# A change to a kernel

A Trainium2 kernel in Tile for eight cores. Each change is traced through the code before it is run; then its result is given, and at the end why.

## The inputs

From the reference program:

~~~python
kernel_name = 'mk_flamingo_gated_d2_seqx_r8_c36bc8'
~~~

The reference program's inputs, by name, type and shape, before any split over the cores:

~~~text
x: bfloat16 [8, 56, 128]
ctx_1024: bfloat16 [8, 1500, 128]
g_xattn: bfloat16 [2]
g_ffn: bfloat16 [2]
L0_xattn_Wq: bfloat16 [128, 128]
L0_xattn_bq: bfloat16 [128]
L0_xattn_Wk: bfloat16 [128, 128]
L0_xattn_bk: bfloat16 [128]
L0_xattn_Wv: bfloat16 [128, 128]
L0_xattn_bv: bfloat16 [128]
L0_xattn_Wo: bfloat16 [128, 128]
L0_xattn_bo: bfloat16 [128]
L0_ffn_Wr: bfloat16 [128, 8]
L0_ffn_W1: bfloat16 [8, 128, 512]
L0_ffn_b1: bfloat16 [8, 512]
L0_ffn_W2: bfloat16 [8, 512, 128]
L0_ffn_b2: bfloat16 [8, 128]
L1_xattn_Wk: bfloat16 [128, 128]
L1_xattn_Wv: bfloat16 [128, 128]
L1_xattn_bv: bfloat16 [128]
L1_xattn_Wq: bfloat16 [128, 128]
L1_xattn_bq: bfloat16 [128]
L1_xattn_Wo: bfloat16 [128, 128]
L1_xattn_bo: bfloat16 [128]
L1_ffn_w1: bfloat16 [512, 128]
L1_ffn_conv_w: bfloat16 [512, 1, 3]
L1_ffn_conv_b: bfloat16 [512]
L1_ffn_w2: bfloat16 [128, 512]
~~~

## The kernel

This version passes the check below. Parts that the changes do not touch are left out, as marked.

~~~python
import numpy as np
import ml_dtypes
import concourse.bass as bass
import concourse.tile as tile
from concourse import mybir
F32 = mybir.dt.float32
BF = mybir.dt.bfloat16
F16 = mybir.dt.float16
ALU = mybir.AluOpType
ACT = mybir.ActivationFunctionType
AX = mybir.AxisListType
S = 56
D = 128
H = 16
E = 8
NT = 12
KT = 125
NK = 1500
EPS = 1e-5
MAGIC = 12582912.0
LNEXP = "natural_log_exp_and_others"
def input_shard_spec():
    b = ("core_a", "core_b", "hbm")
    return {"x": (b, None, None), "ctx_1024": (b, None, None)}
def kernel(tc, ins, outs):
    nc = tc.nc
    V, A, G, T = nc.vector, nc.scalar, nc.gpsimd, nc.tensor
    out = outs[0]
    p = np.arange(128)
    cb = np.zeros((128, 128 + 448), np.float32)
    cb[:, 0:128] = np.arange(128)[None, :]
    diag = np.full((128, E, S), 99.0, np.float32)
    for t in range(S):
        diag[t, :, t] = np.arange(E)
    cb[:, 128:] = diag.reshape(128, -1)
    const_b = nc.inline_tensor(cb.astype(ml_dtypes.bfloat16), "const_b")
    with (
        tc.sbuf_pool(name="w", bufs=1) as wp,
        tc.sbuf_pool(name="s", bufs=1) as sp,
# ... lines 40 to 49 stand in the diff
        psc = psc_cm.__enter__()
        sched = tc.manual_schedule()
        sched.__enter__()
        x_sb = W("x_sb", [S, D])
        ctx = W("ctx", [KT, NT, D])
        ctx_d = ins["ctx_1024"][0].rearrange("(p t) d -> p t d", t=NT)
        wq, wk, wv, wo = (W("w" + n, [D, D]) for n in "qkvo")
        cB = W("cB", [128, 576])
        dma = nc.sync.dma_start
        dma(out=x_sb[:], in_=ins["x"][0])
        dma(out=ctx[:, 0:2, :], in_=ctx_d[:, 0:2, :])
        dma(out=wk[:], in_=ins["L0_xattn_Wk"][:, :])
        dma(out=wq[:], in_=ins["L0_xattn_Wq"][:, :])
        dma(out=ctx[:, 2:6, :], in_=ctx_d[:, 2:6, :])
        dma(out=wv[:], in_=ins["L0_xattn_Wv"][:, :])
        dma(out=ctx[:, 6:12, :], in_=ctx_d[:, 6:12, :])
        dma(out=wo[:], in_=ins["L0_xattn_Wo"][:, :])
        wr = W("wr", [D, E])
        dma(out=wr[:], in_=ins["L0_ffn_Wr"][:, :])
        lwk, lwv, lwq, lwo = (W("l" + n, [D, D]) for n in ("wk", "wv", "wq", "wo"))
        f1 = W("f1", [128, 4, D])
        f2 = W("f2", [D, 512])
        cw = W("cw", [128, 4, 3])
        dma(out=f1[:], in_=ins["L1_ffn_w1"].rearrange("(p c) d -> p c d", c=4))
        dma(out=f2[:], in_=ins["L1_ffn_w2"][:, :])
        dma(out=cw[:], in_=ins["L1_ffn_conv_w"].rearrange("(p c) o k -> p c (o k)", c=4))
        for t_, k_ in ((lwk, "Wk"), (lwq, "Wq"), (lwo, "Wo"), (lwv, "Wv")):
            dma(out=t_[:], in_=ins["L1_xattn_" + k_][:, :])
        dma(out=cB[:], in_=const_b[:, :])
        w1 = W("w1", [D, E, 512])
        w2 = W("w2", [128, E, 4, D])
        w1d = ins["L0_ffn_W1"].rearrange("e d f -> d e f")
        w2d = ins["L0_ffn_W2"].rearrange("e (p c) d -> p e c d", c=4)
        for i in range(4):
            dma(out=w1[:, 2 * i:2 * i + 2], in_=w1d[:, 2 * i:2 * i + 2])
        for i in range(4):
            dma(out=w2[:, 2 * i:2 * i + 2], in_=w2d[:, 2 * i:2 * i + 2])
        row_list = [
            ("bq", "L0_xattn_bq", 128), ("gx", "g_xattn", 2), ("gf", "g_ffn", 2), ("bv", "L0_xattn_bv", 128),
            ("bo", "L0_xattn_bo", 128), ("bv1", "L1_xattn_bv", 128), ("bq1", "L1_xattn_bq", 128),
            ("bo1", "L1_xattn_bo", 128), ("cvb", "L1_ffn_conv_b", 512),
        ]
        rows = W("rows", [1, sum(n for _, _, n in row_list)])
        ro = {}
        off = 0
        for nm_, key, n in row_list:
            ro[nm_] = (off, n, key)
            off += n
        def row(nm_):
            o, n, _ = ro[nm_]
            return rows[0:1, o:o + n]
        def load_row(nm_, eng=G):
            eng.dma_start(out=row(nm_), in_=ins[ro[nm_][2]][:].unsqueeze(0))
        ones_b = W("ones_b", [128, 128])
        V.memset(ones_b[:], 1.0)
        zero_b = W("zero_b", [128, 128])
        V.memset(zero_b[:], 0.0)
        bank = pacc.tile([128, 512], F32, name="bank")
        def warm(*ns):
            jk = mps("junk", [128, 512])
            for n in ns:
                T.matmul(jk[:, 0:n], zero_b[:], ones_b[:, 0:1].to_broadcast([128, n]), start=True, stop=True)
        warm(*([256] * 10))
        epsc = W("epsc", [128, 1], F32)
        V.memset(epsc[:], EPS)
        ctxT = W("ctxT", [D, 1504])
        V.memset(ctxT[:, NK:1504], 0.0)
        kT = W("kT", [D, 1504])
        V.memset(kT[:, NK:1504], 0.0)
        vvX = W("vvX", [KT, NT, 576])
        onX = W("onX", [KT, 576])
        V.memset(vvX[:, 0:4], 0.0)
        V.memset(onX[:], 0.0)
        V.memset(onX[:].rearrange("p (i x) -> p i x", x=144)[:, :, 0:128]
                 .rearrange("p i (j y) -> p i j y", y=32)[:, :, :, 0:8], 1.0)
        idb_t = W("idb", [128, 128])
        G.affine_select(out=idb_t[:], in_=ones_b[:], pattern=[[-1, 128]], compare_op=ALU.is_equal,
                        fill=0.0, base=0, channel_multiplier=1)
        idb = idb_t[:]
        load_row("bq")
        hm0 = W("hm0", [128, H])
        G.affine_select(out=hm0[:], in_=ones_b[:, 0:H], pattern=[[-8, H]],
                        compare_op=ALU.is_ge, fill=0.0, base=0, channel_multiplier=1)
        hm1 = W("hm1", [128, H])
        G.affine_select(out=hm1[:], in_=hm0[:], pattern=[[8, H]],
                        compare_op=ALU.is_ge, fill=0.0, base=7, channel_multiplier=-1)
        hmask = W("hmask", [128, 8, S])
        for hh in range(2):
            G.tensor_copy(hmask[64 * hh:64 * hh + 64],
                          hm1[64 * hh:64 * hh + 64, 8 * hh:8 * hh + 8].unsqueeze(2).to_broadcast([64, 8, S]))
        for nm_ in ("gx", "gf", "bv", "bo", "bq1"):
            load_row(nm_)
        G.memset(vvX[:, 4:6].bitcast(F32), 0.0)
        G.memset(vvX[:, 6:12].bitcast(F32), 0.0)
        for nm_ in ("bv1", "bo1", "cvb"):
            load_row(nm_)
        idf_t = W("idf", [128, 128], F32)
        G.tensor_copy(idf_t[:], idb)
        idf = idf_t[:]
        ones_f = W("ones_f", [128, 128], F32)
        G.memset(ones_f[:], 1.0)
        b1 = W("b1", [128, 512])
        b2 = W("b2", [128, D])
        G.memset(b1[:], 0.0)
        G.memset(b2[:], 0.0)
        G.dma_start(out=b1[0:E, :], in_=ins["L0_ffn_b1"][:, :])
        G.dma_start(out=b2[0:E, :], in_=ins["L0_ffn_b2"][:, :])
        cmat = W("cmat", [128, 128])
        G.tensor_scalar(cmat[:], idb, -1.0 / D, None, ALU.add)
        oh = W("oh", [S, 128])
        G.memset(oh[:], 0.0)
        ohs = W("ohs", [S, 128])
        G.memset(ohs[:], 0.0)
        idh = W("idh", [S, S], F16)
        G.tensor_copy(idh[:], idb[0:S, 0:S])
        xqT = W("xqT", [D, 58], BF)
        G.memset(xqT[:], 0.0)
        xc3 = W("xc3", [S, 129], F32)
        G.memset(xc3[:, 128:129], float(1e-5 * np.sqrt(EPS)))
        am2 = W("am2", [S, 3], F32)
        G.memset(am2[:, 2:3], 1e-5)
        m15 = W("m15", [128, 1], F32)
        G.memset(m15[:], -1536.0)
        cvb = W("cvb_r", [1, 4, 128])
        G.tensor_copy(cvb[:], row("cvb").rearrange("o (p c) -> o c p", c=4))
        A.preload_act_table_set(LNEXP)
        def rstd(name, src, scale):
            l = st(name + "_ln", [S, 1])
            A.activation(l[:], src, ACT.Ln, bias=epsc[0:S], scale=scale)
            r = st(name + "_r", [S, 1])
            A.activation(r[:], l[:], ACT.Exp, scale=-0.5)
            return r
        def stats(name, ap):
            b6 = st(name + "_b6", [S, 6])
            V.bn_stats(b6[:], ap)
            mv = st(name + "_mv", [S, 2])
            V.bn_aggr(mv[:], b6[:])
            return mv
        CK = [(0, 2), (2, 4), (6, 4), (10, 2)]
        def ctx_t(c):
            t0, n = CK[c]
            cps = mps("ctxT_ps", [128, 4, 128], BF)
            for j in range(n):
                T.transpose(cps[:, j, 0:KT], ctx[:, t0 + j, :], idb[0:KT, 0:KT])
            return cps
        def ctx_ev(c, cps, cp):
            t0, n = CK[c]
            cp(ctxT[:, KT * t0:KT * (t0 + n)].rearrange("p (j k) -> p j k", j=n), cps[:, 0:n, 0:KT])
        def k_proj(c):
            t0, n = CK[c]
            kps = mps("k_ps", [128, 500])
            T.matmul(kps[:, 0:KT * n], wk[:], ctxT[:, KT * t0:KT * (t0 + n)], start=True, stop=True)
            return kps
        def k_ev(c, kps, cp):
            t0, n = CK[c]
            cp(kT[:, KT * t0:KT * (t0 + n)], kps[:, 0:KT * n])
        def v_proj(c):
            t0, n = CK[c]
            vps = mps("v_ps", [128, 4, 128])
            for j in range(n):
                t = t0 + j
                T.matmul(vps[:, j, :], ctxT[:, KT * t:KT * t + 128], wv[:], start=True, stop=True)
            for j in range(n):
                dst = (vvX[:, t0 + j, :].rearrange("p (i x) -> p i x", x=144)[:, :, 0:128]
                       .rearrange("p i (j y) -> p i j y", y=32)[:, :, :, 0:8])
                V.tensor_copy(dst, vps[0:KT, j, :].rearrange("p (j i y) -> p i j y", j=4, i=4))
        mv = stats("l1", x_sb[:])
        r0 = rstd("l1", mv[:, 1:2], 1.0)
        cps = ctx_t(0)
        ctx_ev(0, cps, A.copy)
        warm(256, 256, 128)
        xh = st("xh", [S, D], BF)
        V.tensor_scalar_sub(xh[:], x_sb[:], mv[:, 0:1])
        Dr0 = st("Dr0", [S, S], BF)
        V.tensor_scalar_mul(Dr0[:], idb[0:S, 0:S], r0[:])
        xhT_ps = mps("xhT_ps", [128, S])
        T.matmul(xhT_ps[:], xh[:], Dr0[:], start=True, stop=True)
        kps = k_proj(0)
        k_ev(0, kps, A.copy)
        xhT = st("xhT", [D, S], BF)
        V.tensor_copy(xhT[:], xhT_ps[:])
        qT_ps = mps("qT_ps", [128, S])
        T.matmul(qT_ps[:], row("bq"), ones_b[0:1, 0:S], start=True, stop=False)
        T.matmul(qT_ps[:], wq[:], xhT[:], start=False, stop=True)
        qblk = st("qblk", [D, 8, S], BF)
        V.tensor_tensor(qblk[:], qT_ps[:].unsqueeze(1).to_broadcast([D, 8, S]), hmask[:], op=ALU.mult)
        cps = ctx_t(1)
        ctx_ev(1, cps, A.copy)
        sc_t = {}
        pT_t = {}
        acc = bank[:, 0:2 * S].rearrange("p (w s) -> p w s", w=2)
        SC0 = float(1.0 / np.sqrt(8.0))
        def scores(t):
            sc = psc.tile([128, 2, 512], F32, name="sc", tag="sc")
            n = KT if t == 1 else 128
            for hh in range(2):
                T.matmul(sc[0:n, hh, 0:448], kT[64 * hh:64 * hh + 64, KT * t:KT * t + n], qblk[64 * hh:64 * hh + 64],
                         start=True, stop=True, tile_position=(64 * hh, 0))
            sc_t[t] = sc
        def expo(t, split=False):
            pT = wp.tile([KT, H * S], BF, name="pT", tag="pT", bufs=5)
            if split:
                for hh in range(2):
                    A.activation(pT[:, 448 * hh:448 * hh + 448], sc_t[t][0:KT, hh, 0:448], ACT.Exp, scale=SC0)
            else:
                A.activation(pT[:].rearrange("p (a b) -> p a b", a=2), sc_t[t][0:KT, :, 0:448], ACT.Exp, scale=SC0)
            pT_t[t] = pT
        def pv(t):
            pT = pT_t[t]
            for w in range(2):
                for i in range(4):
                    for j in range(4):
                        lw = (vvX[:, t, :] if w == 0 else onX[:])[:, 136 * i + 32 * j:136 * i + 32 * j + 32]
                        h = 4 * j + i
                        T.matmul(acc[32 * j:32 * j + 32, w], lw, pT[:, S * h:S * h + S],
                                 start=(t == 0 and w == 0 and i == 0), stop=(t == NT - 1 and i == 3),
                                 tile_position=(0, 32 * j), skip_group_check=True)
# ... lines 267 to 275 left out
        def pair(n):
# ... lines 277 to 279 left out
            pv(2 * n)
            pv(2 * n + 1)
# ... lines 282 to 290 left out
        pair(1)
        kps = k_proj(3)
        k_ev(3, kps, V.tensor_copy)
        v_proj(2)
        asum = W("asum", [128, 2], F32)
        V.tensor_reduce(asum[:, 0:1], f1[:].rearrange("p c d -> p (c d)"), AX.X, ALU.add, apply_absolute_value=True)
        pair(2)
        v_proj(3)
        tg_ps = mps("tg_ps", [128, 4])
        o = ro["gx"][0]
        T.matmul(tg_ps[:], ones_b[0:1, :], rows[0:1, o:o + 4], start=True, stop=True)
        tg = W("tg", [128, 4], F32)
        A.activation(tg[:], tg_ps[:], ACT.Exp, scale=2.0)
        V.tensor_reduce(asum[:, 1:2], f2[:], AX.X, ALU.add, apply_absolute_value=True)
        V.tensor_scalar_add(tg[:], tg[:], 1.0)
        V.reciprocal(tg[:], tg[:])
        V.tensor_scalar(tg[:], tg[:], -2.0, 1.0, ALU.mult, ALU.add)
        bc2_ps = mps("bc2_ps", [128, 2])
        for i, n_ in enumerate(("bv", "bq1")):
            T.matmul(bc2_ps[:, i:i + 1], row(n_), ones_b[0:1, 0:1], start=True, stop=True)
        pair(3)
        am_ps = mps("am_ps", [128, 2])
        T.matmul(am_ps[:], ones_f[:], asum[:], start=True, stop=True)
        bc2 = W("bc2", [128, 2])
        V.tensor_copy(bc2[:], bc2_ps[:])
        bvb = W("bvb", [128, 2, S])
        V.tensor_copy(bvb[:, 0, :], bc2[:, 0:1].to_broadcast([128, S]))
        am = W("am", [128, 2], F32)
        V.tensor_scalar(am[:], am_ps[:], 1.0 / 65536.0, 1e-5, ALU.mult, ALU.max)
        c0_ps = mps("c0_ps", [S, 128])
        T.matmul(c0_ps[:], bvb[:, 0, :], wo[:], start=True, stop=False)
        T.matmul(c0_ps[:], ones_b[0:1, 0:S], row("bo"), start=False, stop=True)
        wrs_ps = mps("wrs_ps", [128, E])
        T.matmul(wrs_ps[:], ones_b[:], wr[:], start=True, stop=True)
        ws = W("ws", [128, 2], F32)
        V.reciprocal(ws[:], am[:])
        woX = W("woX", [D, 256])
        G.tensor_copy(woX[:, 0:128], wo[:])
        wst = W("wst", [D, 6], F32)
        V.bn_stats(wst[:], wo[:])
        wst2 = W("wst2", [D, 2], F32)
        V.bn_aggr(wst2[:], wst[:])
        def ternary(name, src, k):
            a = W(name + "_a", [128, 512])
            b = W(name + "_b", [128, 512])
            V.tensor_scalar(a[:], src, ws[:, k:k + 1], 0.5, ALU.mult, ALU.is_gt)
            V.tensor_scalar(b[:], src, ws[:, k:k + 1], -0.5, ALU.mult, ALU.is_lt)
            t_ = W(name + "_t", [128, 512])
            V.tensor_tensor(t_[:], a[:], b[:], op=ALU.subtract)
            return t_
        t1 = ternary("t1", f1[:].rearrange("p c d -> p (c d)"), 0)
        cwf = W("cwf", [128, 4, 3], F32)
        V.tensor_scalar(cwf[:], cw[:], am[:, 0:1], 1.0 / 127.0, ALU.mult, ALU.mult)
        V.tensor_scalar_sub(woX[:, 128:256], wo[:], wst2[:, 0:1])
        tks = []
        for k in range(3):
            tk = W("tk%d" % k, [128, 4, D])
            G.tensor_tensor(tk[:], t1[:].rearrange("p (c d) -> p c d", c=4),
                            cwf[:, :, k:k + 1].to_broadcast([128, 4, D]), op=ALU.mult)
            tks.append(tk)
        pair(4)
        xr = W("xr", [S, 2, D], F32)
        V.scalar_tensor_tensor(xr[:, 0, :], c0_ps[:], tg[0:S, 0:1], x_sb[:], ALU.mult, ALU.add)
        xmv = stats("xr", xr[:, 0, :])
        wrc = W("wrc", [D, E], F32)
        V.scalar_tensor_tensor(wrc[:], wrs_ps[:], -1.0 / D, wr[:], ALU.mult, ALU.add)
        V.tensor_scalar_sub(xr[:, 1, :], xr[:, 0, :], xmv[:, 0:1])
        xrT_ps = mps("xrT_ps", [128, S])
        T.transpose(xrT_ps[:], xr[:, 0, :], idf[0:S, 0:S])
        xrT = W("xrT", [D, S], F32)
        bqk_ps = mps("bqk_ps", [128, 1])
        T.matmul(bqk_ps[:], lwk[:], bc2[:, 1:2], start=True, stop=True)
        V.tensor_copy(xrT[:], xrT_ps[:])
        bqk = W("bqk", [D, S])
        V.tensor_copy(bqk[:], bqk_ps[:].to_broadcast([D, S]))
        fsc = W("fsc", [128, 1], F32)
        V.tensor_scalar_mul(fsc[:], am[:, 1:2], tg[:, 3:4])
        pair(5)
        psc_cm.__exit__(None, None, None)
        pt_cm = tc.psum_pool(name="pt", bufs=4, reuse_waits="tile")
# ... lines 371 to 612 stand in the diff
        with tc.collective(replica_groups=[list(range(8))], shared_outs=[every[:]], sems=1) as cc:
            (recv,) = cc.sems
            cc.remote_dma_broadcast_einops(every[:], xo[:], remote_sem=recv, repeat="R p f -> S p R f")
            cc.wait_inc(recv, 16, acquire=[every[:]])
        nc.sync.dma_start(out=out.rearrange("b s d -> s b d"), in_=every[:])
~~~

## The check

Each version is built for the chip and then run in the instruction-level simulator with its race detector on. The run must end, and the outputs must be finite and agree with the reference within bounds. A version can fail by a data race, a semaphore race, a deadlock, NaN or inf, wrong values, a read of memory that it has not written, or a refusal by the build. The simulator fills memory that was never written with NaN and refuses most reads of bytes that still belong to an earlier tile. Tile gives a tile its slot at its first write; tiles of one tag take their slots in the order in which the code first writes them, while other ready work may be reordered; a deadlock over slots is found when the kernel is built.

## Change 1, to the kernel above

~~~diff
--- before.py
+++ after.py
@@ -40,10 +40,14 @@
         tc.psum_pool(name="pacc", bufs=1) as pacc,
         tc.psum_pool(name="pm", bufs=3) as pm,
     ):
+        kept = {}
+        sfx = [""]
         def W(name, shape, dt=BF):
-            return wp.tile(shape, dt, name=name)
+            if name not in kept:
+                kept[name] = wp.tile(shape, dt, name=name)
+            return kept[name]
         def st(name, shape, dt=F32):
-            return sp.tile(shape, dt, name=name)
+            return sp.tile(shape, dt, name=name + sfx[0])
         def mps(name, shape, dt=F32):
             return pm.tile(shape, dt, name=name, tag="m")
         psc_cm = tc.psum_pool(name="psc", bufs=2)
@@ -371,242 +375,326 @@
         pt = pt_cm.__enter__()
         def tps(name, shape):
             return pt.tile(shape, F32, name=name, tag="t")
-        rec = st("rec", [128, S])
-        V.reciprocal(rec[:], acc[:, 1, :])
-        nm = st("nm", [128, S], BF)
-        V.tensor_tensor(nm[:], acc[:, 0, :], rec[:], op=ALU.mult)
-        M_ps = mps("M_ps", [128, 128])
-        T.matmul(M_ps[:], lwq[:], lwk[:], start=True, stop=True)
-        Mb = W("Mb", [D, D])
-        A.copy(Mb[:], M_ps[:])
-        woT_ps = mps("woT_ps", [128, 128], BF)
-        T.transpose(woT_ps[:], lwo[:], idb)
-        lwoT = W("lwoT", [D, D])
-        A.copy(lwoT[:], woT_ps[:])
-        w1k = W("w1k", [D, 3, 4, 128])
-        def w1k_build(k):
-            wps = mps("w1k_ps", [128, 4, 128], BF)
+        tot = W("tot", [1, 1], mybir.dt.int32)
+        xo = W("xo", [S, D])
+        def neg_max_row(name, mx3, n):
+            mx = st(name + "_m", [n, 1], BF)
+            V.tensor_reduce(mx[:], mx3[:], AX.X, ALU.max)
+            r_ps = bank[0:1, 384:384 + n]
+            T.matmul(r_ps, mx[:], idb[0:n, 0:n], start=True, stop=True)
+            r = st(name, [1, n], BF)
+            V.tensor_scalar_mul(r[:], r_ps, -1.0)
+            return r[:]
+        def tail(safe):
+            rec = st("rec", [128, S])
+            V.reciprocal(rec[:], acc[:, 1, :])
+            if not safe:
+                cl0 = st("cl0", [128, S])
+                G.tensor_scalar(cl0[:], rec[:], 1e-25, 1e25, ALU.max, ALU.min)
+                ok0 = st("ok0", [128, S], BF)
+                G.tensor_tensor(cl0[:], cl0[:], rec[:], op=ALU.subtract)
+                G.tensor_scalar(ok0[:], cl0[:], 0.0, None, ALU.is_equal)
+            nm = st("nm", [128, S], BF)
+            V.tensor_tensor(nm[:], acc[:, 0, :], rec[:], op=ALU.mult)
+            if not safe:
+                M_ps = mps("M_ps", [128, 128])
+                T.matmul(M_ps[:], lwq[:], lwk[:], start=True, stop=True)
+                Mb = W("Mb", [D, D])
+                A.copy(Mb[:], M_ps[:])
+                woT_ps = mps("woT_ps", [128, 128], BF)
+                T.transpose(woT_ps[:], lwo[:], idb)
+                lwoT = W("lwoT", [D, D])
+                A.copy(lwoT[:], woT_ps[:])
+            w1k = W("w1k", [D, 3, 4, 128])
+            def w1k_build(k):
+                wps = mps("w1k_ps", [128, 4, 128], BF)
+                for c in range(4):
+                    T.transpose(wps[:, c, :], tks[k][:, c, :], idb)
+                V.tensor_copy(w1k[:, k], wps[:])
+            if not safe:
+                w1k_build(0)
+            x1T_ps = tps("x1T_ps", [128, S])
+            T.matmul(x1T_ps[:], woX[:, 0:128], nm[:], start=True, stop=True)
+            x1_ps = tps("x1_ps", [S, 128])
+            T.matmul(x1_ps[:], nm[:], woX[:, 128:256], start=True, stop=True)
+            x1T = st("x1T", [D, S])
+            V.scalar_tensor_tensor(x1T[:], x1T_ps[:], tg[:, 0:1], xrT[:], ALU.mult, ALU.add)
+            xc1 = st("xc1", [S, D], BF)
+            V.scalar_tensor_tensor(xc1[:], x1_ps[:], tg[0:S, 0:1], xr[:, 1, :], ALU.mult, ALU.add)
+            rl_ps = tps("rl_ps", [S, E])
+            T.matmul(rl_ps[:], x1T[:], wrc[:], start=True, stop=True)
+            sq = st("sq", [S, D])
+            ss1 = st("ss1", [S, 1])
+            A.activation(sq[:], xc1[:], ACT.Square, accum_out=ss1[:])
+            r1 = rstd("l2", ss1[:], 1.0 / D)
+            m8 = st("m8", [S, 8])
+            V.max(m8[:], rl_ps[:])
+            ix = st("ix", [S, 8], mybir.dt.uint32)
+            V.max_index(ix[:], m8[:], rl_ps[:])
+            z0 = st("z0", [S, E])
+            V.tensor_scalar_sub(z0[:], rl_ps[:], m8[:, 0:1])
+            ixf = st("ixf", [S, 1])
+            V.tensor_copy(ixf[:], ix[:, 0:1])
+            ex = st("ex", [S, E])
+            esum = st("esum", [S, 1])
+            A.activation(ex[:], z0[:], ACT.Exp, scale=r1[:], accum_out=esum[:])
+            A.preload_act_table(ACT.Gelu)
+            G.tensor_scalar(oh[:, 0:E], cB[0:S, 0:E], ixf[:], None, ALU.is_equal)
+            if not safe:
+                w1k_build(1)
+                w1k_build(2)
+                bv1_ps = mps("bv1_ps", [128, 1])
+                T.matmul(bv1_ps[:], row("bv1"), ones_b[0:1, 0:1], start=True, stop=True)
+                N_ps = mps("N_ps", [128, 128])
+                T.matmul(N_ps[:], lwv[:], lwoT[:], start=True, stop=True)
+            bv1c = W("bv1c", [128, 1])
+            B1 = st("B1", [S, E, S], BF)
+            xm_ps = [tps("xm_ps%d" % g, [128, 4, S]) for g in range(2)]
+            xm = st("xm", [D, E, S], BF)
+            for g in range(2):
+                V.tensor_scalar(B1[:, 4 * g:4 * g + 4].rearrange("p e t -> p (e t)"), cB[0:S, 128 + 224 * g:352 + 224 * g],
+                                ixf[:], r1[:], ALU.is_equal, ALU.mult)
+                T.matmul(xm_ps[g][:], xc1[:], B1[:, 4 * g:4 * g + 4], start=True, stop=True)
+            oT_ps = [tps("oT_ps%d" % g, [128, S]) for g in range(1)]
+            T.matmul(oT_ps[0][:], oh[:], idb[0:S, 0:S], start=True, stop=True)
+            if not safe:
+                V.tensor_copy(bv1c[:], bv1_ps[:])
+            sr = st("sr", [S, 1])
+            V.reciprocal(sr[:], esum[:])
+            V.tensor_scalar_mul(sr[:], sr[:], tg[0:S, 2:3])
+            G.tensor_scalar(ohs[:, 0:E], oh[:, 0:E], sr[:], None, ALU.mult)
+            oT = st("oT", [128, 2, S], BF)
+            for g in range(2):
+                V.tensor_copy(xm[:, 4 * g:4 * g + 4], xm_ps[g][:])
+            V.tensor_copy(oT[:, 0, :], oT_ps[0][:])
+            B2 = st("B2", [S, E, S], BF)
+            V.tensor_scalar(B2[:].rearrange("p e t -> p (e t)"), cB[0:S, 128:576], ixf[:], sr[:], ALU.is_equal, ALU.mult)
+            w1v = w1[:].rearrange("d e (p c) -> d e c p", c=4)
+            b1v = b1[:].rearrange("e (p c) -> e c p", c=4)
+            mk = st("mk", [128, E, S], BF)
+            hg = st("hg", [128, 4, S], BF)
+            hm = st("hm", [128, 4, E, S], BF)
+            h_ps = {}
+            def w1_mm(c):
+                h_ps[c] = tps("h_ps", [128, S])
+                for e in range(E):
+                    T.matmul(h_ps[c][:], w1v[:, e, c, :], xm[:, e, :], start=(e == 0), stop=False)
+                T.matmul(h_ps[c][:], b1v[:, c, :], oT[:, 0, :], start=False, stop=True)
+                A.activation(hg[:, c, :], h_ps[c][:], ACT.Gelu)
+            w1_mm(0)
+            mk_ps = mps("mk_ps", [128, E, S])
+            T.matmul(mk_ps[:], ones_b[0:S, :], B2[:], start=True, stop=True)
+            A.copy(mk[:, 4:8], mk_ps[:, 4:8])
+            V.tensor_copy(mk[:, 0:4], mk_ps[:, 0:4])
+            w1_mm(1)
+            x2T_ps = mps("x2T_ps", [128, S])
+            T.matmul(x2T_ps[:], idf, x1T[:], start=True, stop=False)
+            w1_mm(2)
+            def w2_mm(c):
+                V.tensor_tensor(hm[:, c], hg[:, c, :].unsqueeze(1).to_broadcast([128, E, S]), mk[:], op=ALU.mult)
+                for e in range(E):
+                    T.matmul(x2T_ps[:], w2[:, e, c, :], hm[:, c, e, :], start=False, stop=(c == 3 and e == E - 1))
+            w2_mm(0)
+            oT1_ps = tps("oT1_ps", [128, S])
+            T.matmul(oT1_ps[:], ohs[:], idb[0:S, 0:S], start=True, stop=True)
+            w1_mm(3)
+            A.preload_act_table_set(LNEXP)
+            w2_mm(1)
+            V.tensor_copy(oT[:, 1, :], oT1_ps[:])
+            w2_mm(2)
+            T.matmul(x2T_ps[:], b2[:], oT[:, 1, :], start=False, stop=False)
+            w2_mm(3)
+            if not safe:
+                Mc_ps = tps("Mc_ps", [128, 128])
+                T.matmul(Mc_ps[:], cmat[:], Mb[:], start=True, stop=True)
+            Mc = W("Mc", [D, D])
+            if not safe:
+                A.copy(Mc[:], Mc_ps[:])
+            s1 = [(mps if safe else tps)("s1_%d" % g, [128, 4, S]) for g in range(3)]
+            def s1_pre(g):
+                for j in range(4):
+                    t = 4 * g + j
+                    T.matmul(s1[g][:, j, :], ctxT[:, KT * t:KT * t + 128], bqk[:], start=(j == 0), stop=False,
+                             skip_group_check=True)
+            x2Tb = st("x2Tb", [D, S], BF)
+            V.tensor_copy(x2Tb[:], x2T_ps[:])
+            x2T = st("x2T", [D, S])
+            V.tensor_copy(x2T[:], x2T_ps[:])
+            xcT_ps = mps("xcT_ps", [128, S])
+            T.matmul(xcT_ps[:], cmat[:], x2Tb[:], start=True, stop=True)
+            q1_ps = mps("q1_ps", [128, S])
+            T.matmul(q1_ps[:], Mc[:], x2Tb[:], start=True, stop=True)
+            sqT = st("sqT", [D, S], BF)
+            A.activation(sqT[:], xcT_ps[:], ACT.Square)
+            s1_pre(0)
+            ss2_ps = tps("ss2_ps", [128, S])
+            T.matmul(ss2_ps[:], ones_b[:], sqT[:], start=True, stop=True)
+            s1_pre(1)
+            s1_pre(2)
+            lnT = st("lnT", [D, S])
+            A.activation(lnT[:], ss2_ps[:], ACT.Ln, bias=epsc[:], scale=1.0 / D)
+            r2b = st("r2b", [D, S])
+            A.activation(r2b[:], lnT[:], ACT.Exp, scale=-0.5)
+            x2_ps = mps("x2_ps", [S, 128])
+            T.transpose(x2_ps[:], x2T[:], idf)
+            Nb = W("Nb", [D, 256])
+            if not safe:
+                V.tensor_scalar_mul(Nb[:, 0:128], N_ps[:], tg[:, 1:2])
+                nst = W("nst", [D, 6], F32)
+                V.bn_stats(nst[:], Nb[:, 0:128])
+                nst2 = W("nst2", [D, 2], F32)
+                V.bn_aggr(nst2[:], nst[:])
+            qT1 = st("qT1", [D, S], BF)
+            V.tensor_tensor(qT1[:], q1_ps[:], r2b[:], op=ALU.mult)
+            p1 = st("p1", [KT, NT, S], BF)
+            if safe:
+                mx1 = st("mx1", [S, 3])
+                for c in range(3):
+                    m_ps = tps("m1_ps", [S, 500])
+                    T.matmul(m_ps[:], bqk[:], ctxT[:, 500 * c:500 * c + 500], start=True, stop=False)
+                    T.matmul(m_ps[:], qT1[:], ctxT[:, 500 * c:500 * c + 500], start=False, stop=True)
+                    V.tensor_reduce(mx1[:, c:c + 1], m_ps[:], AX.X, ALU.max)
+                nr1 = neg_max_row("nr1", mx1, S)
+            for g in range(3):
+                for j in range(4):
+                    t = 4 * g + j
+                    T.matmul(s1[g][:, j, :], ctxT[:, KT * t:KT * t + 128], qT1[:], start=False, stop=not safe,
+                             skip_group_check=True)
+                    if safe:
+                        T.matmul(s1[g][:, j, :], ones_b[0:1, :], nr1, start=False, stop=True, skip_group_check=True)
+                A.activation(p1[:, 4 * g:4 * g + 4, :], s1[g][0:KT], ACT.Exp, scale=float(1.0 / np.sqrt(128.0)))
+            if not safe:
+                V.tensor_scalar_sub(Nb[:, 128:256], Nb[:, 0:128], nst2[:, 0:1])
+                V.tensor_copy(bvb[:, 1, :], bv1c[:].to_broadcast([128, S]))
+                c1_ps = mps("c1_ps", [S, 128])
+                T.matmul(c1_ps[:], bvb[:, 1, :], lwoT[:], start=True, stop=False)
+                T.matmul(c1_ps[:], ones_b[0:1, 0:S], row("bo1"), start=False, stop=True)
+            c1 = W("c1", [S, D], F32)
+            if not safe:
+                V.tensor_scalar_mul(c1[:], c1_ps[:], tg[0:S, 1:2])
+                cnt_ps = mps("cnt_ps", [S, 1])
+                T.matmul(cnt_ps[:], ok0[:], ones_b[:, 0:1], start=True, stop=True)
+                cnt = st("cnt", [S, 1], BF)
+                V.tensor_copy(cnt[:], cnt_ps[:])
+            x2r = st("x2r", [S, 2, D])
+            V.tensor_tensor(x2r[:, 0, :], x2_ps[:], c1[:], op=ALU.add)
+            mv2b = stats("x2r", x2r[:, 0, :])
+            V.tensor_scalar_sub(x2r[:, 1, :], x2r[:, 0, :], mv2b[:, 0:1])
+            if not safe:
+                t2 = ternary("t2", f2[:], 1)
+            u_ps = bank[:, 128:128 + S]
+            d_ps = mps("d_ps", [S, 1])
+            for g in range(3):
+                for t in range(4 * g, 4 * g + 4):
+                    T.matmul(u_ps, ctx[:, t, :], p1[:, t, :], start=(t == 0), stop=(t == NT - 1))
+                for t in range(4 * g, 4 * g + 4):
+                    T.matmul(d_ps[:], p1[:, t, :], ones_b[0:KT, 0:1], start=(t == 0), stop=(t == NT - 1))
+            ub = st("ub", [D, S], BF)
+            V.tensor_copy(ub[:], u_ps)
+            y_ps = tps("y_ps", [S, 256])
+            T.matmul(y_ps[:], ub[:], Nb[:], start=True, stop=True)
+            rd = st("rd", [S, 1])
+            V.reciprocal(rd[:], d_ps[:])
+            if not safe:
+                cl1 = st("cl1", [S, 1])
+                G.tensor_scalar(cl1[:], rd[:], 1e-25, 1e25, ALU.max, ALU.min)
+                ok1 = st("ok1", [S, 1], BF)
+                G.tensor_tensor(cl1[:], cl1[:], rd[:], op=ALU.subtract)
+                G.tensor_scalar(ok1[:], cl1[:], 0.0, None, ALU.is_equal)
+            f_ps = [tps("f_ps%d" % hh, [S, 256]) for hh in range(2)]
+            for hh in range(2):
+                T.matmul(f_ps[hh][:], ones_b[0:1, 0:S], cvb[:, 2 * hh:2 * hh + 2].rearrange("o c p -> o (c p)"),
+                         start=True, stop=False)
+            if not safe:
+                w2ps = mps("w2T_ps", [128, 4, 128], BF)
+                for c in range(4):
+                    T.transpose(w2ps[:, c, :], t2[:].rearrange("p (a c) -> p a c", c=4)[:, :, c], idb)
+            w2T = W("w2T", [128, 4, D])
+            V.scalar_tensor_tensor(xc3[:, 0:128], y_ps[:, 128:256], rd[:], x2r[:, 1, :], ALU.mult, ALU.add)
+            amx = st("amx", [S, 1])
+            V.tensor_reduce(amx[:], xc3[:], AX.X, ALU.max, apply_absolute_value=True)
+            ss3 = st("ss3", [S, 1])
+            A.activation(sq[:], xc3[:, 0:128], ACT.Square, accum_out=ss3[:])
+            r3 = rstd("l4", ss3[:], 1.0 / D)
+            A.preload_act_table(ACT.Silu)
+            if not safe:
+                A.copy(w2T[:], w2ps[:])
+            ic3 = st("ic3", [S, 1])
+            V.reciprocal(ic3[:], amx[:])
+            q0 = st("q0", [S, D])
+            V.tensor_scalar(q0[:], xc3[:, 0:128], ic3[:], 127.0, ALU.mult, ALU.mult)
+            q1b = st("q1b", [S, D], BF)
+            V.tensor_scalar(q1b[:], q0[:], MAGIC, -MAGIC, ALU.add, ALU.add)
+            Dq = st("Dq", [S, S], BF)
+            V.tensor_scalar(Dq[:], idb[0:S, 0:S], amx[:], r3[:], ALU.mult, ALU.mult)
+            xq_ps = mps("xq_ps", [128, S])
+            T.matmul(xq_ps[:], q1b[:], Dq[:], start=True, stop=True)
+            V.tensor_copy(xqT[:, 1:57], xq_ps[:])
+            sl = st("sl", [S, 512])
+            for hh in range(2):
+                for k in range(3):
+                    T.matmul(f_ps[hh][:], xqT[:, k:k + S], w1k[:, k, 2 * hh:2 * hh + 2].rearrange("d c p -> d (c p)"),
+                             start=False, stop=(k == 2))
+                A.activation(sl[:, 256 * hh:256 * hh + 256], f_ps[hh][:], ACT.Silu)
+            x3 = st("x3", [S, D])
+            V.scalar_tensor_tensor(x3[:], y_ps[:, 0:128], rd[:], x2r[:, 0, :], ALU.mult, ALU.add)
+            if not safe:
+                tot_ps = mps("tot_ps", [1, 1])
+                T.matmul(tot_ps[:], cnt[:], ones_b[0:S, 0:1], start=True, stop=False)
+                T.matmul(tot_ps[:], ok1[:], ones_b[0:S, 0:1], start=False, stop=True)
+                V.tensor_copy(tot[:], tot_ps[:])
+            for hh in range(2):
+                V.tensor_reduce(am2[:, hh:hh + 1], sl[:, 256 * hh:256 * hh + 256], AX.X, ALU.max, apply_absolute_value=True)
+            cc4 = st("cc4", [S, 1])
+            am2j = st("am2j", [S, 3])
+            V.tensor_scalar(am2j[:], am2[:], 1.0 / 127.0, None, ALU.mult, ALU.max, accum_out=cc4[:])
+            ic4 = st("ic4", [S, 1])
+            V.reciprocal(ic4[:], cc4[:])
+            q2 = st("q2", [S, 4, 128], F16)
+            q2T = st("q2T", [128, 4, S], BF)
+            for hh in range(2):
+                V.tensor_scalar(q2[:, 2 * hh:2 * hh + 2].rearrange("s c p -> s (c p)"), sl[:, 256 * hh:256 * hh + 256],
+                                ic4[:], 1536.0, ALU.mult, ALU.add)
+                q2T_ps = mps("q2T_ps", [128, 2, S], F16)
+                for c in range(2):
+                    T.transpose(q2T_ps[:, c, :], q2[:, 2 * hh + c, :], idh[:])
+                A.activation(q2T[:, 2 * hh:2 * hh + 2], q2T_ps[:], ACT.Identity, bias=m15[:])
+            osc = st("osc", [S, 1])
+            V.tensor_scalar_mul(osc[:], cc4[:], fsc[0:S])
+            y2_ps = tps("y2_ps", [S, 128])
             for c in range(4):
-                T.transpose(wps[:, c, :], tks[k][:, c, :], idb)
-            V.tensor_copy(w1k[:, k], wps[:])
-        w1k_build(0)
-        x1T_ps = tps("x1T_ps", [128, S])
-        T.matmul(x1T_ps[:], woX[:, 0:128], nm[:], start=True, stop=True)
-        x1_ps = tps("x1_ps", [S, 128])
-        T.matmul(x1_ps[:], nm[:], woX[:, 128:256], start=True, stop=True)
-        x1T = st("x1T", [D, S])
-        V.scalar_tensor_tensor(x1T[:], x1T_ps[:], tg[:, 0:1], xrT[:], ALU.mult, ALU.add)
-        xc1 = st("xc1", [S, D], BF)
-        V.scalar_tensor_tensor(xc1[:], x1_ps[:], tg[0:S, 0:1], xr[:, 1, :], ALU.mult, ALU.add)
-        rl_ps = tps("rl_ps", [S, E])
-        T.matmul(rl_ps[:], x1T[:], wrc[:], start=True, stop=True)
-        sq = st("sq", [S, D])
-        ss1 = st("ss1", [S, 1])
-        A.activation(sq[:], xc1[:], ACT.Square, accum_out=ss1[:])
-        r1 = rstd("l2", ss1[:], 1.0 / D)
-        m8 = st("m8", [S, 8])
-        V.max(m8[:], rl_ps[:])
-        ix = st("ix", [S, 8], mybir.dt.uint32)
-        V.max_index(ix[:], m8[:], rl_ps[:])
-        z0 = st("z0", [S, E])
-        V.tensor_scalar_sub(z0[:], rl_ps[:], m8[:, 0:1])
-        ixf = st("ixf", [S, 1])
-        V.tensor_copy(ixf[:], ix[:, 0:1])
-        ex = st("ex", [S, E])
-        esum = st("esum", [S, 1])
-        A.activation(ex[:], z0[:], ACT.Exp, scale=r1[:], accum_out=esum[:])
-        A.preload_act_table(ACT.Gelu)
-        G.tensor_scalar(oh[:, 0:E], cB[0:S, 0:E], ixf[:], None, ALU.is_equal)
-        w1k_build(1)
-        w1k_build(2)
-        bv1_ps = mps("bv1_ps", [128, 1])
-        T.matmul(bv1_ps[:], row("bv1"), ones_b[0:1, 0:1], start=True, stop=True)
-        N_ps = mps("N_ps", [128, 128])
-        T.matmul(N_ps[:], lwv[:], lwoT[:], start=True, stop=True)
-        bv1c = W("bv1c", [128, 1])
-        B1 = st("B1", [S, E, S], BF)
-        xm_ps = [tps("xm_ps%d" % g, [128, 4, S]) for g in range(2)]
-        xm = st("xm", [D, E, S], BF)
-        for g in range(2):
-            V.tensor_scalar(B1[:, 4 * g:4 * g + 4].rearrange("p e t -> p (e t)"), cB[0:S, 128 + 224 * g:352 + 224 * g],
-                            ixf[:], r1[:], ALU.is_equal, ALU.mult)
-            T.matmul(xm_ps[g][:], xc1[:], B1[:, 4 * g:4 * g + 4], start=True, stop=True)
-        oT_ps = [tps("oT_ps%d" % g, [128, S]) for g in range(1)]
-        T.matmul(oT_ps[0][:], oh[:], idb[0:S, 0:S], start=True, stop=True)
-        V.tensor_copy(bv1c[:], bv1_ps[:])
-        sr = st("sr", [S, 1])
-        V.reciprocal(sr[:], esum[:])
-        V.tensor_scalar_mul(sr[:], sr[:], tg[0:S, 2:3])
-        G.tensor_scalar(ohs[:, 0:E], oh[:, 0:E], sr[:], None, ALU.mult)
-        oT = st("oT", [128, 2, S], BF)
-        for g in range(2):
-            V.tensor_copy(xm[:, 4 * g:4 * g + 4], xm_ps[g][:])
-        V.tensor_copy(oT[:, 0, :], oT_ps[0][:])
-        B2 = st("B2", [S, E, S], BF)
-        V.tensor_scalar(B2[:].rearrange("p e t -> p (e t)"), cB[0:S, 128:576], ixf[:], sr[:], ALU.is_equal, ALU.mult)
-        w1v = w1[:].rearrange("d e (p c) -> d e c p", c=4)
-        b1v = b1[:].rearrange("e (p c) -> e c p", c=4)
-        mk = st("mk", [128, E, S], BF)
-        hg = st("hg", [128, 4, S], BF)
-        hm = st("hm", [128, 4, E, S], BF)
-        h_ps = {}
-        def w1_mm(c):
-            h_ps[c] = tps("h_ps", [128, S])
-            for e in range(E):
-                T.matmul(h_ps[c][:], w1v[:, e, c, :], xm[:, e, :], start=(e == 0), stop=False)
-            T.matmul(h_ps[c][:], b1v[:, c, :], oT[:, 0, :], start=False, stop=True)
-            A.activation(hg[:, c, :], h_ps[c][:], ACT.Gelu)
-        w1_mm(0)
-        mk_ps = mps("mk_ps", [128, E, S])
-        T.matmul(mk_ps[:], ones_b[0:S, :], B2[:], start=True, stop=True)
-        A.copy(mk[:, 4:8], mk_ps[:, 4:8])
-        V.tensor_copy(mk[:, 0:4], mk_ps[:, 0:4])
-        w1_mm(1)
-        x2T_ps = mps("x2T_ps", [128, S])
-        T.matmul(x2T_ps[:], idf, x1T[:], start=True, stop=False)
-        w1_mm(2)
-        def w2_mm(c):
-            V.tensor_tensor(hm[:, c], hg[:, c, :].unsqueeze(1).to_broadcast([128, E, S]), mk[:], op=ALU.mult)
-            for e in range(E):
-                T.matmul(x2T_ps[:], w2[:, e, c, :], hm[:, c, e, :], start=False, stop=(c == 3 and e == E - 1))
-        w2_mm(0)
-        oT1_ps = tps("oT1_ps", [128, S])
-        T.matmul(oT1_ps[:], ohs[:], idb[0:S, 0:S], start=True, stop=True)
-        w1_mm(3)
-        A.preload_act_table_set(LNEXP)
-        w2_mm(1)
-        V.tensor_copy(oT[:, 1, :], oT1_ps[:])
-        w2_mm(2)
-        T.matmul(x2T_ps[:], b2[:], oT[:, 1, :], start=False, stop=False)
-        w2_mm(3)
-        Mc_ps = tps("Mc_ps", [128, 128])
-        T.matmul(Mc_ps[:], cmat[:], Mb[:], start=True, stop=True)
-        Mc = W("Mc", [D, D])
-        A.copy(Mc[:], Mc_ps[:])
-        s1 = [tps("s1_%d" % g, [128, 4, S]) for g in range(3)]
-        def s1_pre(g):
-            for j in range(4):
-                t = 4 * g + j
-                T.matmul(s1[g][:, j, :], ctxT[:, KT * t:KT * t + 128], bqk[:], start=(j == 0), stop=False,
-                         skip_group_check=True)
-        x2Tb = st("x2Tb", [D, S], BF)
-        V.tensor_copy(x2Tb[:], x2T_ps[:])
-        x2T = st("x2T", [D, S])
-        V.tensor_copy(x2T[:], x2T_ps[:])
-        xcT_ps = mps("xcT_ps", [128, S])
-        T.matmul(xcT_ps[:], cmat[:], x2Tb[:], start=True, stop=True)
-        q1_ps = mps("q1_ps", [128, S])
-        T.matmul(q1_ps[:], Mc[:], x2Tb[:], start=True, stop=True)
-        sqT = st("sqT", [D, S], BF)
-        A.activation(sqT[:], xcT_ps[:], ACT.Square)
-        s1_pre(0)
-        ss2_ps = tps("ss2_ps", [128, S])
-        T.matmul(ss2_ps[:], ones_b[:], sqT[:], start=True, stop=True)
-        s1_pre(1)
-        s1_pre(2)
-        lnT = st("lnT", [D, S])
-        A.activation(lnT[:], ss2_ps[:], ACT.Ln, bias=epsc[:], scale=1.0 / D)
-        r2b = st("r2b", [D, S])
-        A.activation(r2b[:], lnT[:], ACT.Exp, scale=-0.5)
-        x2_ps = mps("x2_ps", [S, 128])
-        T.transpose(x2_ps[:], x2T[:], idf)
-        Nb = W("Nb", [D, 256])
-        V.tensor_scalar_mul(Nb[:, 0:128], N_ps[:], tg[:, 1:2])
-        nst = W("nst", [D, 6], F32)
-        V.bn_stats(nst[:], Nb[:, 0:128])
-        nst2 = W("nst2", [D, 2], F32)
-        V.bn_aggr(nst2[:], nst[:])
-        qT1 = st("qT1", [D, S], BF)
-        V.tensor_tensor(qT1[:], q1_ps[:], r2b[:], op=ALU.mult)
-        p1 = st("p1", [KT, NT, S], BF)
-        for g in range(3):
-            for j in range(4):
-                t = 4 * g + j
-                T.matmul(s1[g][:, j, :], ctxT[:, KT * t:KT * t + 128], qT1[:], start=False, stop=True, skip_group_check=True)
-            A.activation(p1[:, 4 * g:4 * g + 4, :], s1[g][0:KT], ACT.Exp, scale=float(1.0 / np.sqrt(128.0)))
-        V.tensor_scalar_sub(Nb[:, 128:256], Nb[:, 0:128], nst2[:, 0:1])
-        V.tensor_copy(bvb[:, 1, :], bv1c[:].to_broadcast([128, S]))
-        c1_ps = mps("c1_ps", [S, 128])
-        T.matmul(c1_ps[:], bvb[:, 1, :], lwoT[:], start=True, stop=False)
-        T.matmul(c1_ps[:], ones_b[0:1, 0:S], row("bo1"), start=False, stop=True)
-        c1 = W("c1", [S, D], F32)
-        V.tensor_scalar_mul(c1[:], c1_ps[:], tg[0:S, 1:2])
-        x2r = st("x2r", [S, 2, D])
-        V.tensor_tensor(x2r[:, 0, :], x2_ps[:], c1[:], op=ALU.add)
-        mv2b = stats("x2r", x2r[:, 0, :])
-        V.tensor_scalar_sub(x2r[:, 1, :], x2r[:, 0, :], mv2b[:, 0:1])
-        t2 = ternary("t2", f2[:], 1)
-        u_ps = bank[:, 128:128 + S]
-        d_ps = mps("d_ps", [S, 1])
-        for g in range(3):
-            for t in range(4 * g, 4 * g + 4):
-                T.matmul(u_ps, ctx[:, t, :], p1[:, t, :], start=(t == 0), stop=(t == NT - 1))
-            for t in range(4 * g, 4 * g + 4):
-                T.matmul(d_ps[:], p1[:, t, :], ones_b[0:KT, 0:1], start=(t == 0), stop=(t == NT - 1))
-        ub = st("ub", [D, S], BF)
-        V.tensor_copy(ub[:], u_ps)
-        y_ps = tps("y_ps", [S, 256])
-        T.matmul(y_ps[:], ub[:], Nb[:], start=True, stop=True)
-        rd = st("rd", [S, 1])
-        V.reciprocal(rd[:], d_ps[:])
-        f_ps = [tps("f_ps%d" % hh, [S, 256]) for hh in range(2)]
-        for hh in range(2):
-            T.matmul(f_ps[hh][:], ones_b[0:1, 0:S], cvb[:, 2 * hh:2 * hh + 2].rearrange("o c p -> o (c p)"),
-                     start=True, stop=False)
-        w2ps = mps("w2T_ps", [128, 4, 128], BF)
-        for c in range(4):
-            T.transpose(w2ps[:, c, :], t2[:].rearrange("p (a c) -> p a c", c=4)[:, :, c], idb)
-        w2T = W("w2T", [128, 4, D])
-        V.scalar_tensor_tensor(xc3[:, 0:128], y_ps[:, 128:256], rd[:], x2r[:, 1, :], ALU.mult, ALU.add)
-        amx = st("amx", [S, 1])
-        V.tensor_reduce(amx[:], xc3[:], AX.X, ALU.max, apply_absolute_value=True)
-        ss3 = st("ss3", [S, 1])
-        A.activation(sq[:], xc3[:, 0:128], ACT.Square, accum_out=ss3[:])
-        r3 = rstd("l4", ss3[:], 1.0 / D)
-        A.preload_act_table(ACT.Silu)
-        A.copy(w2T[:], w2ps[:])
-        ic3 = st("ic3", [S, 1])
-        V.reciprocal(ic3[:], amx[:])
-        q0 = st("q0", [S, D])
-        V.tensor_scalar(q0[:], xc3[:, 0:128], ic3[:], 127.0, ALU.mult, ALU.mult)
-        q1b = st("q1b", [S, D], BF)
-        V.tensor_scalar(q1b[:], q0[:], MAGIC, -MAGIC, ALU.add, ALU.add)
-        Dq = st("Dq", [S, S], BF)
-        V.tensor_scalar(Dq[:], idb[0:S, 0:S], amx[:], r3[:], ALU.mult, ALU.mult)
-        xq_ps = mps("xq_ps", [128, S])
-        T.matmul(xq_ps[:], q1b[:], Dq[:], start=True, stop=True)
-        V.tensor_copy(xqT[:, 1:57], xq_ps[:])
-        sl = st("sl", [S, 512])
-        for hh in range(2):
-            for k in range(3):
-                T.matmul(f_ps[hh][:], xqT[:, k:k + S], w1k[:, k, 2 * hh:2 * hh + 2].rearrange("d c p -> d (c p)"),
-                         start=False, stop=(k == 2))
-            A.activation(sl[:, 256 * hh:256 * hh + 256], f_ps[hh][:], ACT.Silu)
-        x3 = st("x3", [S, D])
-        V.scalar_tensor_tensor(x3[:], y_ps[:, 0:128], rd[:], x2r[:, 0, :], ALU.mult, ALU.add)
-        for hh in range(2):
-            V.tensor_reduce(am2[:, hh:hh + 1], sl[:, 256 * hh:256 * hh + 256], AX.X, ALU.max, apply_absolute_value=True)
-        cc4 = st("cc4", [S, 1])
-        am2j = st("am2j", [S, 3])
-        V.tensor_scalar(am2j[:], am2[:], 1.0 / 127.0, None, ALU.mult, ALU.max, accum_out=cc4[:])
-        ic4 = st("ic4", [S, 1])
-        V.reciprocal(ic4[:], cc4[:])
-        q2 = st("q2", [S, 4, 128], F16)
-        q2T = st("q2T", [128, 4, S], BF)
-        for hh in range(2):
-            V.tensor_scalar(q2[:, 2 * hh:2 * hh + 2].rearrange("s c p -> s (c p)"), sl[:, 256 * hh:256 * hh + 256],
-                            ic4[:], 1536.0, ALU.mult, ALU.add)
-            q2T_ps = mps("q2T_ps", [128, 2, S], F16)
-            for c in range(2):
-                T.transpose(q2T_ps[:, c, :], q2[:, 2 * hh + c, :], idh[:])
-            A.activation(q2T[:, 2 * hh:2 * hh + 2], q2T_ps[:], ACT.Identity, bias=m15[:])
-        osc = st("osc", [S, 1])
-        V.tensor_scalar_mul(osc[:], cc4[:], fsc[0:S])
-        y2_ps = tps("y2_ps", [S, 128])
-        for c in range(4):
-            T.matmul(y2_ps[:], q2T[:, c, :], w2T[:, c, :], start=(c == 0), stop=(c == 3))
-        xo = st("xo", [S, D], BF)
-        V.scalar_tensor_tensor(xo[:], y2_ps[:], osc[:], x3[:], ALU.mult, ALU.add)
+                T.matmul(y2_ps[:], q2T[:, c, :], w2T[:, c, :], start=(c == 0), stop=(c == 3))
+            V.scalar_tensor_tensor(xo[:], y2_ps[:], osc[:], x3[:], ALU.mult, ALU.add)
+        tail(False)
+        def shifted_attention():
+            nr = st("nr0", [1, 2, 8, S], BF)
+            for g in range(8):
+                r = 64 * (g // 4)
+                jj = 2 * (g % 4)
+                mx = st("mx0_%d" % g, [112, 3])
+                for c in range(3):
+                    m_ps = tps("m0_ps", [112, 500])
+                    T.matmul(m_ps[:], qblk[r:r + 64, jj:jj + 2, :].rearrange("p a s -> p (a s)"),
+                             kT[r:r + 64, 500 * c:500 * c + 500], start=True, stop=True, tile_position=(r, 0))
+                    V.tensor_reduce(mx[:, c:c + 1], m_ps[:], AX.X, ALU.max)
+                row_ = neg_max_row("nr0_%d" % g, mx, 112)
+                V.tensor_copy(nr[:, g // 4, jj:jj + 2, :].rearrange("p a s -> p (a s)"), row_)
+            for t in range(NT):
+                pT = wp.tile([KT, H * S], BF, name="pT", tag="pT", bufs=5)
+                for hh in range(2):
+                    sc = tps("scs", [128, 448])
+                    T.matmul(sc[:], kT[64 * hh:64 * hh + 64, KT * t:KT * t + 128], qblk[64 * hh:64 * hh + 64],
+                             start=True, stop=False, tile_position=(64 * hh, 0))
+                    T.matmul(sc[:], ones_b[0:1, :], nr[:, hh].rearrange("p a s -> p (a s)"), start=False, stop=True)
+                    A.activation(pT[:, 448 * hh:448 * hh + 448], sc[0:KT], ACT.Exp, scale=SC0)
+                pT_t[t] = pT
+                pv(t)
+        flag = nc.values_load(tot[0:1, 0:1], min_val=0, max_val=128 * S + S)
+        with tc.If(flag < 128 * S + S):
+            sfx[0] = "_s"
+            A.preload_act_table_set(LNEXP)
+            shifted_attention()
+            tail(True)
         pt_cm.__exit__(None, None, None)
         sched.__exit__(None, None, None)
         every = W("every", [S, 8, D])
~~~

### Trace

1. The hunks, in order.
 - `W` becomes memoised in `kept`, and `st` appends `sfx[0]` to names.
 - `tot` (int32 [1,1]) and `xo` move up into `wp`. `neg_max_row` uses columns 384 onward of `bank`.
 - The tail becomes `tail(safe)`. It adds `cl0`, `ok0`, `cnt`, `cl1`, `ok1`, and PSUM tiles `cnt_ps` and `tot_ps` (tag "m").
 - When safe, `s1` moves from tag "t" to tag "m", and `m1_ps` (tag "t") and `nr1` appear.
 - `shifted_attention` is new: `m0_ps` and `scs` (tag "t"), `nr0`, `pT`, and a second run of `pv`.
 - `values_load` of `tot` is followed by `tc.If(flag < 128 * S + S)`, holding the shifted attention and `tail(True)`.

2. Memory. PSUM holds `bank` (1 bank), `pm` with 3 "m" slots, and `pt` with 4 "t" slots once `psc` has closed: 8 banks. `[112, 500]` fp32 is 2000 bytes and `[128, 448]` is 1792, so each fits a bank. In SBUF the "_s" copies add roughly 20 KB per partition (`hm` 3584, `sl` 2048, `p1` 1344, five of 896 or so, and small ones). The large weights, `w1` and `w2` at 8192 each and `vvX` at 13824, are kept once. Nothing approaches 208 KiB.

3. Are the names reused in the safe pass written first? `Mc`, `Nb`, `c1`, `w2T`, `w1k` and `bv1c` are fetched from `kept`, and `tail(False)` wrote all of them. `nst2`, `N_ps`, `bv1_ps` and `t2` are read only under `if not safe`. `ok0`, `ok1` and `cnt` are likewise local to the first pass. Every safe read has a writer.

4. Is the flag right on ordinary data? `pv` uses `lw` starting at 136*i+32*j, and the ones of `onX` start at 144*i+32*j, so they fall at local columns 8i..8i+7. Over i = 0..3 all 32 rows of each j receive a denominator, so 128 partitions are finite. `ok0` then sums to 128 in each of 56 columns, and 128 is exact in bf16. `tot` = 56*128 + 56 = 7224 = 128*S+S, so the branch is skipped when all reciprocals lie within 1e-25..1e25. The Pool instructions added read only SBUF (`rec`, `rd`), which meets the Trainium skill's rule that GpSimd cannot touch PSUM. The ordinary path keeps its values.

5. Slots of "m" in `tail(False)`. `N_ps` is held until `Nb[:, 0:128]` is written. `mk_ps`, `x2T_ps`, `xcT_ps`, `q1_ps` and `x2_ps` share the other two. `xcT_ps` follows `mk_ps`; `q1_ps` follows the copies of `x2T_ps`; `x2_ps` follows the Square that frees `xcT_ps`. `c1_ps`, `cnt_ps` and `d_ps` come after `N_ps` and `q1_ps` are freed. `tot_ps` comes after `d_ps` has been read by `rd` and `w2ps` copied. None waits on a later TensorE instruction.

6. Slots of "m" in `tail(True)`. First writes run in this order: `mk_ps`, `x2T_ps`, `xcT_ps`, `q1_ps`, `s1_0`, `s1_1`, `s1_2`, `x2_ps`, `d_ps`, `xq_ps`, `q2T_ps`. With three slots:
 - `mk_ps` takes 0, `x2T_ps` 1, `xcT_ps` 2.
 - `q1_ps` takes 0 after the `mk` copies.
 - `s1_0` takes 1 after `x2Tb` and `x2T` are copied.
 - `s1_1` takes 2 after `A.activation(sqT[:], xcT_ps[:], ACT.Square)`.
 - `s1_2` needs 0, freed by `V.tensor_tensor(qT1[:], q1_ps[:], r2b[:], op=ALU.mult)`.

7. Does `s1_pre(2)` hang on that last wait? `qT1` needs `r2b`, then `lnT`, then `ss2_ps`. The `ss2_ps` matmul is written before `s1_pre(1)` and `s1_pre(2)`, so TensorE reaches it. Slot 0 is freed and `s1_2` is written. This wait resolves.

8. Next in TensorE's text is `T.transpose(x2_ps[:], x2T[:], idf)`, with `x2_ps = mps(...)`. The three slots are now held by `s1_0`, `s1_1` and `s1_2`. What frees the earliest? Its last reader is `A.activation(p1[:, 4 * g:4 * g + 4, :], s1[g][0:KT], ACT.Exp, ...)` with g = 0. That needs the matmuls `T.matmul(s1[g][:, j, :], ..., qT1[:], start=False, stop=not safe, ...)` and the `nr1` matmul, all written after the transpose on TensorE. The transpose waits for the Exp, and the Exp waits for matmuls behind the transpose.

9. Could those matmuls move ahead? They do not depend on `x2_ps`: `m1_ps` uses tag "t", and `nr1` uses `bank`. A free reordering would therefore escape. The region, however, sits inside `sched = tc.manual_schedule()`, entered near the top and left only after the `If` block. The hand interleaving in the text (`warm`, `w1k_build` between steps) is consistent with keeping written order. The Trainium skill also states that matmuls start and complete in program order, so the queue itself cannot skip a blocked transpose. In written order the cycle closes. Before the change `s1` took "t" slots, so it never competed with `x2_ps`.

10. Does the branch being skipped at run time matter? The slots are planned when the kernel is built, and the `If` body is traced like any code. A cycle there stops the build whatever `flag` holds.

11. Slots of "t" in the safe part. `ss2_ps`, three `m1_ps`, `y_ps` and two `f_ps` follow tiles already read, and each `m1_ps` is freed by its own `tensor_reduce`. `m0_ps` and `scs` likewise free by their own readers. This tag closes.

12. `bank` in the branch. `neg_max_row` writes one row at columns 384..495 with `start=True`, clearing the bits of quadrant 0 of that bank. In the shifted attention it finishes before `pv(0)`, which begins its accumulation with its own start. In the tail, `nr1` is done before `u_ps` starts. No open group is cut.

13. Row tiles in `scs`. For hh = 1 the first matmul uses rows 64..127 and the second has K = 1 at partition 0, both into one bank. The Trainium skill warns about different row tiles sharing a bank at once. These matmuls run only if the branch executes, and step 4 shows it normally does not.

14. Weighing. The slot cycle in step 8 is fixed by the text: three "m" slots, three live `s1` tiles, and a fourth "m" tile written before any of them can be read out. It is met at build, ahead of anything in step 13. The remaining doubt is whether the manual schedule lets later matmuls pass the transpose. The forecast is a deadlock found by the build.

Verdict before the run: it deadlocks (chance of passing: 22 in 100).

### Result

The version deadlocked.

~~~text
concourse.bass_interp.DeadlockException: Deadlock detected!
Tile x2_ps_2030 (needed by I-2031, InstMatmult from kernel.py::539) is waiting for a slot of tag 'm' of pool 'pm' (bufs=3); all of that tag's slots are held by s1_0_1999, s1_1_2000, s1_2_2001.
If the tiles on a line above must be live at the same time, raise bufs= for their tag or give some of them another tag.
Core 0, ins I-2037, InstMatmult from kernel.py::554 deadlocked waiting for instruction I-2031, InstMatmult from kernel.py::539 to start in instruction I-2037
Core 0, ins I-2038, InstMatmult from kernel.py::555 deadlocked waiting for instruction I-2037, InstMatmult from kernel.py::554 to start in instruction I-2038
Core 0, ins I-2039, InstTensorReduce from kernel.py::556 deadlocked waiting for instruction I-2038, InstMatmult from kernel.py::555 to complete in instruction I-2039
Core 0, ins I-2041, InstMatmult from kernel.py::554 deadlocked waiting for instruction I-2037, InstMatmult from kernel.py::554 to start in instruction I-2041
Core 0, ins I-2041, InstMatmult from kernel.py::554 deadlocked waiting for instruction I-2038, InstMatmult from kernel.py::555 to start in instruction I-2041
Core 0, ins I-2042, InstMatmult from kernel.py::555 deadlocked waiting for instruction I-2037, InstMatmult from kernel.py::554 to start in instruction I-2042
Core 0, ins I-2043, InstTensorReduce from kernel.py::556 deadlocked waiting for instruction I-2042, InstMatmult from kernel.py::555 to complete in instruction I-2043
Core 0, ins I-2043, InstTensorReduce from kernel.py::556 deadlocked waiting for instruction I-2037, InstMatmult from kernel.py::554 to start in instruction I-2043
Core 0, ins I-2043, InstTensorReduce from kernel.py::556 deadlocked waiting for instruction I-2039, InstTen
~~~

## Trying a fix

Step 8 found this fault: `x2_ps_2030`, first written by I-2031 (line 539), waits while `s1_0_1999`, `s1_1_2000` and `s1_2_2001` fill tag 'm'. I-2037 (line 554), the first `m1_ps` matmul, queues behind it. The message is cut at its end. `s1` must leave 'm'.

~~~diff
--- before.py
+++ after.py
@@ -511,5 +511,5 @@
             if not safe:
                 A.copy(Mc[:], Mc_ps[:])
-            s1 = [(mps if safe else tps)("s1_%d" % g, [128, 4, S]) for g in range(3)]
+            s1 = [tps("s1_%d" % g, [128, 4, S]) for g in range(3)]
             def s1_pre(g):
                 for j in range(4):
~~~

With `s1` on tag 't', `x2_ps` takes the slot that `x2T_ps` gave up. Tag 't' then holds three `s1` tiles and `ss2_ps`, exactly four; each `m1_ps` in turn uses the slot freed by `lnT` or by the previous `tensor_reduce`. PSUM stays at 8 banks. The risk left is a fault the deadlock hid: the value load or the branch join. A pass is more likely than not. Chance of passing: 77 in 100.

The patched version passed the check.

The run confirms that tag "t" has room for `s1`, and that the deadlock hid no fault the check meets; the patched version was not run on a chip. It cures the fault. It gives up the safe arm's move to "m": with `s1` and `m1_ps` sharing four "t" slots, a second `m1_ps` cannot overlap the reduction of the first. The sentence that `s1` must leave 'm' was too strong: writing the transpose into `x2_ps` after the loop that holds the Exps would also break the cycle.

## Why change 1 failed

The deciding rule comes from the code and the message: a tag with three slots cannot take a fourth tile when each read that would free one of the first three needs matmuls that stand behind that tile's first write on TensorE's queue. Before the change the tail was written once and kept `s1` on tag "t", so the transpose into `x2_ps` found an "m" slot whose readers were written ahead of it.

On a chip. The build stops while the instructions are being ordered, so no program exists and nothing reaches a chip.

The trace in hindsight. Step 8 decided it. The doubt left in step 9, whether later matmuls could pass the transpose, is settled by the message, in which a later matmul waits for the transpose to start.

Step 1 is false where it says that `tot` moves up: `tot` is new in this change, and only `xo` moves, from `sp` to `wp`.

Step 6 has its list of first writes in the right order, but the list is one tile short: `q2T_ps` is two tiles, one for each `hh`. This does not touch the cycle. Step 2's total of "roughly 20 KB" was an estimate and the message does not test it.

The patched version's one changed line does not touch `shifted_attention`; nothing shown tells whether the passing run took that branch.

To carry over. When a change moves tiles to another tag for one arm of a build-time switch, list that tag's first writes in that arm in text order and find the read that frees each slot. If as many tiles as `bufs` are live and another's first write stands, on its engine, ahead of instructions that every one of those reads needs, a schedule that keeps the written order deadlocks, even in a runtime branch.
